# A change to a kernel

A Trainium2 kernel in Tile for eight cores. Each change is traced through the code before it is run; then its result is given, and at the end why.

## The inputs

From the reference program:

~~~python
kernel_name = 'mk_metaformer_d1_conv_nhwc128_321da1'
~~~

The reference program's inputs, by name, type and shape, before any split over the cores:

~~~text
x: bfloat16 [16, 128, 128, 128]
L0_conv_wq: bfloat16 [128, 128]
L0_conv_bq: bfloat16 [128]
L0_conv_wk: bfloat16 [128, 128]
L0_conv_bk: bfloat16 [128]
L0_conv_wv: bfloat16 [128, 128]
L0_conv_bv: bfloat16 [128]
L0_conv_wo: bfloat16 [128, 128]
L0_conv_bo: bfloat16 [128]
L0_conv_gamma: bfloat16 [128]
L0_conv_beta: bfloat16 [128]
L0_ffn_gate_w: bfloat16 [64, 128]
L0_ffn_gate_b: bfloat16 [64]
L0_ffn_weight1: bfloat16 [64, 129, 512]
L0_ffn_weight2: bfloat16 [64, 513, 128]
~~~

## The kernel

This version passes the check below.

~~~python
import numpy as np
from concourse import mybir, bass
from concourse.libnrt import PhysicalAddress
import concourse.replica_groups as rg
ALL = ("core_a", "core_b", "hbm")
P = 128
H = 128
W = 128
E = 64
F32 = mybir.dt.float32
BF = mybir.dt.bfloat16
I32 = mybir.dt.int32
U32 = mybir.dt.uint32
AF = mybir.ActivationFunctionType
OP = mybir.AluOpType
NT = 16384
NG = 16
GH = 8
def input_shard_spec():
    return {
        "x": (ALL, None, None, None),
        "L0_ffn_weight1": (ALL, None, None),
        "L0_ffn_weight2": (ALL, None, None),
    }
def _route(arm, r):
    dst = arm.logical - arm.logical % 8 + r
    ph = rg.logical_to_physical_core_id(dst, node_id_4=arm.node_id_4, trn_type="TRN2")
    pa = PhysicalAddress.from_phys(ph, node_id=arm.node_id_4)
    return pa.pnc, pa.rid, rg.get_dma_mask_from_physical(arm.pa.phys, ph)
def _mask_of(arm, src):
    base = arm.logical - arm.logical % 8
    a = rg.logical_to_physical_core_id(base + src, node_id_4=arm.node_id_4, trn_type="TRN2")
    b = rg.logical_to_physical_core_id(base, node_id_4=arm.node_id_4, trn_type="TRN2")
    return bin(rg.get_dma_mask_from_physical(a, b)).count("1")
def kernel(tc, ins, outs):
    nc = tc.nc
    x, out = ins["x"], outs[0]
    pid = nc.partition_id()
    v, s, g, te, sy = nc.vector, nc.scalar, nc.gpsimd, nc.tensor, nc.sync
    iota_np = np.tile(np.arange(128, dtype=np.float32), (128, 1))
    ident_np = np.eye(128, dtype=np.float32)
    hb = np.arange(128) // 16
    mask_np = np.where(hb[:, None] == hb[None, :], 0.0, -1e30).astype(np.float32)
    off_np = np.zeros((128, 64), np.float32)
    for q in range(8):
        off_np[:64, q * 8:q * 8 + 8] = 16 * q
        off_np[64:, q * 8:q * 8 + 8] = 16 * q + 1
    const_np = np.concatenate([iota_np, ident_np, mask_np, off_np, np.triu(np.ones((128, 128), np.float32), 1)], axis=1)
    const_d = nc.inline_tensor(const_np)
    from contextlib import ExitStack
    with ExitStack() as es:
        cp = es.enter_context(tc.sbuf_pool(name="const", bufs=1))
        big = es.enter_context(tc.sbuf_pool(name="big", bufs=1))
        wk = es.enter_context(tc.sbuf_pool(name="work", bufs=2))
        w1p = es.enter_context(tc.sbuf_pool(name="work1", bufs=1))
        sqp = es.enter_context(tc.sbuf_pool(name="sqp", bufs=3))
        sm = es.enter_context(tc.sbuf_pool(name="small", bufs=2))
        dr = es.enter_context(tc.tile_pool(name="dram", bufs=1, space=bass.MemoryType.DRAM))
        pst = es.enter_context(tc.psum_pool(name="pst", bufs=2))
        psq = es.enter_context(tc.psum_pool(name="psq", bufs=2))
        psl = es.enter_context(tc.psum_pool(name="psl", bufs=1))
        psm = es.enter_context(tc.psum_pool(name="psm", bufs=2))
        X = [big.tile([P, H, W], BF, name=f"X{b}") for b in range(2)]
        xhp = es.enter_context(tc.sbuf_pool(name="xhp", bufs=2))
        XH = [xhp.tile([P, H, W], BF, name=f"XH{b}", tag="xh") for b in range(2)]
        tdram = dr.tile([2 * NT, W], BF, name="tdram")
        land = dr.tile([7, 8, P, 32 * W], BF, name="land")
        for c in range(8):
            sy.dma_start(out=X[0][:, 16 * c:16 * c + 16, :], in_=x[0, :, 16 * c:16 * c + 16, :])
        s.preload_act_table_set("natural_log_exp_and_others")
        cst = cp.tile([P, 576], F32, name="cst")
        s.dma_start(out=cst[:], in_=const_d[:, :])
        iota, identf, hmask, offt = cst[:, 0:128], cst[:, 128:256], cst[:, 256:384], cst[:, 384:448]
        ident = cp.tile([P, P], BF, name="ident")
        v.tensor_copy(ident[:], identf)
        wall = cp.tile([P, 4, P], BF, name="wall")
        for i, n in enumerate(("wq", "wk", "wv", "wo")):
            s.dma_start(out=wall[:, i, :], in_=ins["L0_conv_" + n][:, :])
        gwn = cp.tile([E, W], BF, name="gwn")
        s.dma_start(out=gwn[:], in_=ins["L0_ffn_gate_w"][:, :])
        qk_b = cp.tile([1, 2, P], BF, name="qkb")
        s.dma_start(out=qk_b[:, 0, :], in_=ins["L0_conv_bq"][:].unsqueeze(0))
        s.dma_start(out=qk_b[:, 1, :], in_=ins["L0_conv_bk"][:].unsqueeze(0))
        gb = cp.tile([P, 2, W], BF, name="gb")
        s.dma_start(out=gb[:, 0, :], in_=ins["L0_conv_gamma"][:].partition_broadcast(P))
        s.dma_start(out=gb[:, 1, :], in_=ins["L0_conv_beta"][:].partition_broadcast(P))
        for c in range(8):
            sy.dma_start(out=X[1][:, 16 * c:16 * c + 16, :], in_=x[1, :, 16 * c:16 * c + 16, :])
        b1n = cp.tile([8, 512], BF, name="b1n")
        b2n = cp.tile([8, P], BF, name="b2n")
        s.dma_start(out=b1n[:], in_=ins["L0_ffn_weight1"][:, 128, :])
        s.dma_start(out=b2n[:], in_=ins["L0_ffn_weight2"][:, 512, :])
        wT = cp.tile([P, 3, P], BF, name="wT")
        for j, i in enumerate((0, 1, 3)):
            pt = pst.tile([P, 1024], BF, name="pt")
            te.transpose(pt[:, :P], wall[:, i, :], ident[:])
            v.tensor_copy(wT[:, j, :], pt[:, :P])
        gwT = cp.tile([P, E], BF, name="gwT")
        gmn = cp.tile([E, 1], F32, name="gmn")
        v.tensor_reduce(gmn[:], gwn[:], mybir.AxisListType.X, OP.add)
        v.tensor_scalar(gmn[:], gmn[:], 1.0 / 128, None, OP.mult)
        gwc = cp.tile([E, W], BF, name="gwc")
        v.tensor_scalar(gwc[:], gwn[:], gmn[:], None, OP.subtract)
        pt = pst.tile([P, 1024], BF, name="pt")
        te.transpose(pt[:, :E], gwc[:], ident[:E, :E])
        v.tensor_copy(gwT[:], pt[:, :E])
        b1T = cp.tile([P, 8, 4], F32, name="b1T")
        b2T = cp.tile([P, 8], F32, name="b2T")
        pt = pst.tile([P, 1024], BF, name="pt")
        for j in range(4):
            te.transpose(pt[:, 8 * j:8 * j + 8], b1n[:].rearrange("e (p j) -> e j p", j=4)[:, j, :], ident[:8, :8])
        te.transpose(pt[:, 32:40], b2n[:], ident[:8, :8])
        v.tensor_copy(b1T[:].rearrange("p e j -> p j e"), pt[:, 0:32].rearrange("p (j e) -> p j e", j=4))
        v.tensor_copy(b2T[:], pt[:, 32:40])
        def stats(st, n, eps, tag, pp=P):
            d = sm.tile([pp, n], F32, name="d_" + tag)
            vv = sm.tile([pp, n], F32, name="v_" + tag)
            rs = sm.tile([pp, n], F32, name="r_" + tag)
            mn = sm.tile([pp, n], F32, name="m_" + tag)
            v.tensor_tensor(d[:], st[:, :, 1], st[:, :, 4], OP.subtract)
            v.tensor_tensor(vv[:], st[:, :, 2], st[:, :, 5], OP.add)
            v.scalar_tensor_tensor(d[:], d[:], 32.0, d[:], OP.mult, OP.mult)
            v.tensor_tensor(vv[:], vv[:], d[:], OP.add)
            s.activation(rs[:], vv[:], AF.Ln, bias=epsc[0:pp, eps:eps + 1], scale=1.0 / 128)
            s.activation(rs[:], rs[:], AF.Exp, scale=-0.5)
            v.tensor_tensor(mn[:], st[:, :, 1], st[:, :, 4], OP.add)
            v.scalar_tensor_tensor(mn[:], mn[:], -0.5, rs[:], OP.mult, OP.mult)
            return mn, rs
        a1o = [cp.tile([P, 8, 8], BF, name=f"a1o{b}") for b in range(2)]
        a2o = [cp.tile([P, 8, 8], BF, name=f"a2o{b}") for b in range(2)]
        pland = [cp.tile([P, 8, 520], BF, name=f"pland{b}") for b in range(2)]
        cand = []
        cc = es.enter_context(tc.collective(
            replica_groups=[list(range(8))],
            shared_outs=[land[:]] + [t[:] for t in a1o + a2o + pland], sems=14))
        def send_part(st):
            b, h0 = st // 4, (st % 4) * 32
            for arm in tc.SwitchCoreId([mybir.EngineType.Pool], n=128):
                r = arm.logical % 8
                if r == 0:
                    if st == 0:
                        cc.wait_entry_barrier(synchronizes=[land[:, 0]])
                    cc.wait_inc(cc.sems[st], sum(_mask_of(arm, k) for k in range(1, 8)), acquire=[land[:, st]])
                else:
                    pp, rid, m = _route(arm, 0)
                    cc.remote_dma(land[r - 1, st], X[b][:, h0:h0 + 32, :].rearrange("p h w -> p (h w)"),
                                  remote_sem=cc.sems[st], pid=pp, routing_id=rid, dma_engine_mask=m)
            with tc.If(pid == 0):
                qs = [sy.dma_start(out=out[b, :, h0:h0 + 32, :], in_=X[b][:, h0:h0 + 32, :])]
                for k in range(1, 8):
                    qs.append(sy.dma_start(out=out[2 * k + b, :, h0:h0 + 32, :].rearrange("c h w -> c (h w)"), in_=land[k - 1, st]))
                for n in range(2, 8):
                    tc.add_manual_dep(qs[n].ins, qs[n - 2].ins.name,
                                      mybir.DependencyInfo(mybir.DependencyClass.Sync, mybir.DependencyReason.DATA),
                                      reason="two stores in flight, so that other transfers of this core are not queued behind many")
        epsc = cp.tile([P, 2], F32, name="epsc")
        v.memset(epsc[:, 0:1], 1e-6)
        v.memset(epsc[:, 1:2], 1e-5)
        onec = cp.tile([P, 2], BF, name="onec")
        v.memset(onec[:, 0:1], 1.0)
        v.memset(onec[:, 1:2], 1.0 / 128)
        tri = cp.tile([P, P], BF, name="tri")
        v.tensor_copy(tri[:], cst[:, 448:576])
        S1 = [dict(), dict()]
        def s1_stats(b, q):
            st = sm.tile([P, 16, 6], F32, name="st1")
            for i in range(16):
                v.bn_stats(st[:, i, :], X[b][:, 16 * q + i, :])
            S1[b][q] = stats(st, 16, 0, "a")
        def s1_norm(b, q):
            mn, rs = S1[b][q]
            for i in range(16):
                h = 16 * q + i
                if b == 0 and i % 5 >= 3:
                    s.activation(XH[b][:, h, :], X[b][:, h, :], AF.Identity, bias=mn[:, i:i + 1], scale=rs[:, i:i + 1])
                else:
                    v.tensor_scalar(XH[b][:, h, :], X[b][:, h, :], rs[:, i:i + 1], mn[:, i:i + 1], OP.mult, OP.add)
            g.tensor_tensor(X[b][:, 16 * q:16 * q + 16, :], X[b][:, 16 * q:16 * q + 16, :],
                            gb[:, 1, :].unsqueeze(1).broadcast_to([P, 16, W]), OP.add)
        def s1_gram(b, q):
            if q == 0:
                S1[b]["G"] = psm.tile([P, 512], F32, name="G", tag="st")
            G = S1[b]["G"]
            for k in range(2):
                g0 = 16 * q + 8 * k
                pt = pst.tile([P, 1024], BF, name="pt")
                for i in range(8):
                    te.transpose(pt[:, i * P:(i + 1) * P], XH[b][:, g0 + i, :], ident[:])
                xt = wk.tile([P, 1024], BF, name="xt")
                if b == 1 or k == 1:
                    s.copy(xt[:], pt[:])
                else:
                    v.tensor_copy(xt[:], pt[:])
                for i in range(8):
                    te.matmul(G[:, :P], lhsT=xt[:, i * P:(i + 1) * P], rhs=xt[:, i * P:(i + 1) * P],
                              start=(g0 + i == 0), stop=(g0 + i == H - 1))
        def attn(G):
            Gs = w1p.tile([P, P], BF, name="Gs")
            v.tensor_copy(Gs[:], G[:, :P])
            sp = psm.tile([P, 512], F32, name="sp", tag="st")
            te.matmul(sp[:, 0:P], lhsT=Gs[:], rhs=wT[:, 0, :], start=True, stop=True)
            T1 = w1p.tile([P, P], BF, name="T1")
            v.tensor_copy(T1[:], sp[:, 0:P])
            bqs = sm.tile([1, P], BF, name="bqs")
            v.tensor_scalar(bqs[:], qk_b[:, 0, :], float(NT), None, OP.mult)
            sp = psm.tile([P, 512], F32, name="sp", tag="st")
            te.matmul(sp[:, 0:P], lhsT=T1[:], rhs=wT[:, 1, :], start=True, stop=False)
            te.matmul(sp[:, 0:P], lhsT=bqs[:], rhs=qk_b[:, 1, :], start=False, stop=True)
            am = w1p.tile([P, P], F32, name="am")
            v.tensor_tensor(am[:], sp[:, 0:P], hmask, OP.add)
            nm = sm.tile([P, 1], F32, name="nm")
            v.tensor_reduce(nm[:], am[:], mybir.AxisListType.X, OP.max)
            v.tensor_scalar(nm[:], nm[:], -1.0 / 128, None, OP.mult)
            A = w1p.tile([P, P], F32, name="A")
            zz = sm.tile([P, 1], F32, name="zz")
            s.activation(A[:], am[:], AF.Exp, bias=nm[:], scale=1.0 / 128, accum_out=zz[:])
            v.reciprocal(zz[:], zz[:])
            Ab = w1p.tile([P, P], BF, name="Ab")
            v.tensor_scalar(Ab[:], A[:], zz[:], None, OP.mult)
            sp = psm.tile([P, 512], F32, name="sp", tag="st")
            te.matmul(sp[:, 0:P], lhsT=Ab[:], rhs=wT[:, 2, :], start=True, stop=True)
            U = w1p.tile([P, P], BF, name="U")
            v.tensor_copy(U[:], sp[:, 0:P])
            sp = psm.tile([P, 512], F32, name="sp", tag="st")
            te.matmul(sp[:, 0:P], lhsT=wall[:, 2, :], rhs=U[:], start=True, stop=True)
            MT = wk.tile([P, P], BF, name="MT")
            v.tensor_copy(MT[:], sp[:, 0:P])
            return MT
        def stage2(b, MT, hooks):
            cd = big.tile([P, 136], F32, name=f"cand{b}")
            ci = big.tile([P, 64], U32, name=f"ci{b}")
            cand.append((cd, ci))
            sq, rs2, u, tt, sqt, rs3, SL, LT = {}, {}, {}, {}, {}, {}, {}, {}
            def p0a(i):
                sq[i] = sqp.tile([P, 16, P], BF, name="sq")
                for n in range(4):
                    po = psq.tile([P, 512], F32, name="mm")
                    for k in range(4):
                        te.matmul(po[:, k * P:(k + 1) * P], lhsT=XH[b][:, 16 * i + 4 * n + k, :], rhs=MT[:], start=True, stop=True)
                    s.activation(sq[i][:, 4 * n:4 * n + 4, :].rearrange("p h c -> p (h c)"), po[:], AF.Square, scale=float(128 ** -0.5))
            def tr(i):
                tt[i] = wk.tile([P, 16, P], BF, name="tt")
                sqt[i] = sqp.tile([P, 16, P], BF, name="sqt", tag="sq")
                for n in range(2):
                    pt = pst.tile([P, 1024], BF, name="pt")
                    for k in range(8):
                        te.transpose(pt[:, k * P:(k + 1) * P], X[b][:, 16 * i + 8 * n + k, :], ident[:])
                    v.tensor_copy(tt[i][:, 8 * n:8 * n + 8, :].rearrange("p h c -> p (h c)"), pt[:])
            def sqs(i):
                for n in range(2):
                    s.activation(sqt[i][:, 8 * n:8 * n + 8, :].rearrange("p h c -> p (h c)"),
                                 tt[i][:, 8 * n:8 * n + 8, :].rearrange("p h c -> p (h c)"), AF.Square)
            def p0b(i):
                ss = psm.tile([P, 512], F32, name="ss", tag="st")
                for k in range(16):
                    te.matmul(ss[:, k:k + 1], lhsT=sq[i][:, k, :], rhs=onec[:, 0:1], start=True, stop=True)
                rs2[i] = sm.tile([P, 16], F32, name="rs2")
                s.activation(rs2[i][:], ss[:, 0:16], AF.Ln, bias=epsc[:, 1:2])
                s.activation(rs2[i][:], rs2[i][:], AF.Exp, scale=-0.5)
            def p3a(i):
                SL[i] = w1p.tile([P, 16, E], F32, name="SL")
                for n in range(2):
                    L = psq.tile([P, 512], F32, name="mm")
                    for k in range(8):
                        te.matmul(L[:, k * E:(k + 1) * E], lhsT=tt[i][:, 8 * n + k, :], rhs=gwT[:], start=True, stop=True)
                    v.tensor_tensor(SL[i][:, 8 * n:8 * n + 8, :], L[:].rearrange("p (h e) -> p h e", e=E),
                                    rs3[i][:, 8 * n:8 * n + 8].unsqueeze(2).broadcast_to([P, 8, E]), OP.mult)
                LT[i] = psl.tile([P, 1024], F32, name="LT")
                for k in range(8):
                    te.transpose(LT[i][:, k * P:(k + 1) * P], SL[i][:, 2 * k:2 * k + 2, :].rearrange("p h e -> p (h e)"), identf)
            def p3b(i):
                v.max(cd[:, 8 * i:8 * i + 8], LT[i][:])
                v.max_index(ci[:, 8 * i:8 * i + 8], cd[:, 8 * i:8 * i + 8], LT[i][:])
            def p1(i, ns):
                if 0 in ns:
                    u[i] = wk.tile([P, 16, W], BF, name="u")
                for n in ns:
                    po = psq.tile([P, 512], F32, name="mm")
                    te.matmul(po[:], lhsT=MT[:], rhs=XH[b][:, 16 * i + 4 * n:16 * i + 4 * n + 4, :].rearrange("p h w -> p (h w)"), start=True, stop=True)
                    if b == 1 and n == 1:
                        v.tensor_tensor(u[i][:, 4 * n:4 * n + 4, :], po[:].rearrange("p (h w) -> p h w", w=W),
                                        rs2[i][:, 4 * n:4 * n + 4].unsqueeze(2).broadcast_to([P, 4, W]), OP.mult)
                        continue
                    for k in range(4):
                        s.activation(u[i][:, 4 * n + k, :], po[:, k * P:(k + 1) * P], AF.Copy, scale=rs2[i][:, 4 * n + k:4 * n + k + 1])
                if 3 in ns:
                    g.tensor_tensor(u[i][:], u[i][:], gb[:, 0, :].unsqueeze(1).broadcast_to([P, 16, W]), OP.mult)
            def p2b(i):
                S = psm.tile([P, 512], F32, name="S3", tag="st")
                for z, src in enumerate((tt[i], sqt[i])):
                    for k in range(16):
                        te.matmul(S[:, z * 16 + k:z * 16 + k + 1], lhsT=src[:, k, :], rhs=onec[:, 1:2], start=True, stop=True)
                m3 = sm.tile([P, 2, 16], F32, name="m3")
                v.tensor_copy(m3[:], S[:, 0:32].rearrange("p (z c) -> p z c", z=2))
                q3 = sm.tile([P, 16], F32, name="q3")
                v.tensor_tensor(q3[:], m3[:, 0, :], m3[:, 0, :], OP.mult)
                v.tensor_tensor(q3[:], m3[:, 1, :], q3[:], OP.subtract)
                v.tensor_scalar(q3[:], q3[:], 0.0, None, OP.max)
                rs3[i] = sm.tile([P, 16], F32, name="rs3")
                s.activation(rs3[i][:], q3[:], AF.Ln, bias=epsc[:, 1:2])
                s.activation(rs3[i][:], rs3[i][:], AF.Exp, scale=-0.5)
            def ex(i):
                nq = sm.tile([P, 1], F32, name="nq")
                v.tensor_scalar(nq[:], cd[:, 8 * i:8 * i + 1], -1.0, None, OP.mult)
                ej = w1p.tile([P, 1024], BF, name="ej")
                s.activation(ej[:], LT[i][:], AF.Exp, bias=nq[:], accum_out=cd[:, 128 + i:129 + i])
            def p1b(i):
                xs = X[b][:, 16 * i:16 * i + 16, :]
                v.tensor_tensor(xs, xs, u[i][:], OP.add)
                g.dma_start(out=tdram[b * NT:(b + 1) * NT, :].rearrange("(c h) w -> c h w", c=P)[:, 16 * i:16 * i + 16, :], in_=xs)
                if i % 2 == 1:
                    send_part(4 * b + i // 2)
            def at(f, i, *r):
                if 0 <= i < 8:
                    f(i, *r)
            for it in range(10):
                at(p0a, it)
                if b == 0:
                    at(lambda q: s1_stats(1, q), it)
                at(p0b, it)
                at(p1, it, (0, 1))
                at(p1b, it - 1)
                at(p3a, it - 2)
                at(tr, it - 1)
                at(sqs, it - 1)
                at(p3b, it - 2)
                at(p1, it, (2, 3))
                at(p2b, it - 1)
                at(ex, it - 2)
                if b == 0:
                    at(lambda q: s1_norm(1, q), it - 1)
                    at(lambda q: s1_gram(1, q), it - 1)
                if it in hooks:
                    hooks[it]()
            finish_cand(b)
        def finish_cand(b):
            cd, ci = cand[b]
            hi = sm.tile([P, 64], I32, name="hi")
            lo = sm.tile([P, 64], I32, name="lo")
            cii = ci[:].bitcast(I32)
            v.tensor_scalar(hi[:], cii, 127, 7, OP.bitwise_and, OP.logical_shift_left)
            v.tensor_scalar(lo[:], cii, 7, 1, OP.logical_shift_right, OP.logical_shift_left)
            hf = sm.tile([P, 64], F32, name="hf")
            lf = sm.tile([P, 64], F32, name="lf")
            v.tensor_copy(hf[:], hi[:])
            v.tensor_copy(lf[:], lo[:])
            v.scalar_tensor_tensor(hf[:], hf[:], float(b * NT), offt, OP.add, OP.add)
            v.tensor_tensor(cd[:, 64:128], hf[:], lf[:], OP.add)
        fp = es.enter_context(tc.sbuf_pool(name="ffn", bufs=1))
        scratch = {}
        weights = {}
        def carver(flat, o):
            pos = [o]
            def carve(n, dt):
                m = n if dt == BF else 2 * n
                a = flat[:, pos[0]:pos[0] + m]
                pos[0] += m
                return a if dt == BF else a.bitcast(dt)
            return carve
        def open_scratch(b):
            FB = xhp.tile([P, H, W], BF, name=f"FB{b}", tag="xh")
            flat = FB[:].rearrange("p h w -> p (h w)")
            if b == 0:
                w1 = flat[:, 0:4096].rearrange("p (e h) -> p e h", e=8)
                w2 = flat[:, 4096:8192].rearrange("p (e j o) -> p e j o", e=8, j=4)
                g.dma_start(out=w1, in_=ins["L0_ffn_weight1"][:, 0:128, :].rearrange("e d h -> d e h"))
                g.dma_start(out=w2, in_=ins["L0_ffn_weight2"][:, 0:512, :].rearrange("e (p j) o -> p e j o", j=4))
                weights["w1"], weights["w2"] = w1, w2
            scratch[b] = carver(flat, 8192)
        N6 = 64
        FS = [dict(), dict()]
        def ffn1(b):
            D, carve, cd = FS[b], scratch[b], cand[b][0]
            C = fp.tile([N6, 2, 136], F32, name=f"C{b}")
            v.tensor_copy(C[:, 0, :], cd[0:64, :])
            g.dma_start(out=C[:, 1, :], in_=cd[64:128, :])
            Vc = fp.tile([N6, 128], F32, name="Vc")
            v.tensor_copy(Vc[:].rearrange("p (a k) -> p a k", a=2), C[:, :, 0:64])
            v8 = fp.tile([N6, 8], F32, name=f"v8{b}")
            p8 = fp.tile([N6, 8], U32, name="p8")
            v.max(v8[:], Vc[:])
            v.max_index(p8[:], v8[:], Vc[:])
            pf = fp.tile([N6, 8], F32, name="pf")
            v.tensor_copy(pf[:], p8[:])
            tokc = fp.tile([N6, 128], F32, name="tokc")
            v.tensor_copy(tokc[:].rearrange("p (a k) -> p a k", a=2), C[:, :, 64:128])
            tokf = fp.tile([N6, 8], F32, name=f"tokf{b}")
            for k in range(8):
                jk = sm.tile([N6, 128], F32, name="jk")
                v.scalar_tensor_tensor(jk[:], iota[0:N6], pf[:, k:k + 1], tokc[:], OP.is_equal, OP.mult, accum_out=tokf[:, k:k + 1])
            tokd = fp.tile([N6, 8], U32, name=f"tokd{b}")
            v.tensor_copy(tokd[:], tokf[:])
            gr = carve(1024, BF)[0:N6].rearrange("p (k w) -> p k w", k=8)
            for k in range(8):
                g.indirect_dma_start(out=gr[:, k, :], out_offset=None, in_=tdram[:, :],
                                     in_offset=bass.IndirectOffsetOnAxis(ap=tokd[:, k:k + 1], axis=0))
            n8 = fp.tile([N6, 1], F32, name=f"n8{b}")
            v.tensor_scalar(n8[:], v8[:, 0:1], -1.0, None, OP.mult)
            em = fp.tile([N6, 2, 8], F32, name="em")
            s.activation(em[:], C[:, :, 0:64].rearrange("p a (q k) -> p a q k", k=8)[:, :, :, 0], AF.Exp, bias=n8[:])
            Z = fp.tile([N6, 1], F32, name="Z")
            ej2 = fp.tile([N6, 2, 8], F32, name="ej2")
            v.scalar_tensor_tensor(ej2[:], em[:], 1.0, C[:, :, 128:136], OP.mult, OP.mult, accum_out=Z[:])
            v.reciprocal(Z[:], Z[:])
            tv = fp.tile([N6, 8], F32, name=f"tv{b}")
            s.activation(tv[:], v8[:], AF.Exp, bias=n8[:])
            v.tensor_scalar(tv[:], tv[:], Z[:], None, OP.mult)
            st = fp.tile([N6, 8, 6], F32, name="stg")
            for k in range(8):
                v.bn_stats(st[:, k, :], gr[:, k, :])
            mn, rs = stats(st, 8, 1, "g", N6)
            a8 = fp.tile([N6, 8], F32, name="a8")
            v.tensor_tensor(a8[:], rs[:], tv[:], OP.mult)
            am8 = fp.tile([N6, 8], F32, name="am8")
            bs = fp.tile([N6, 1], F32, name="bs")
            v.scalar_tensor_tensor(am8[:], mn[:], 1.0, tv[:], OP.mult, OP.mult, accum_out=bs[:])
            acc = fp.tile([N6, W], F32, name="acc")
            v.tensor_scalar(acc[:], gr[:, 0, :], a8[:, 0:1], bs[:], OP.mult, OP.add)
            for k in range(1, 8):
                v.scalar_tensor_tensor(acc[:], gr[:, k, :], a8[:, k:k + 1], acc[:], OP.mult, OP.add)
            pb = fp.tile([N6, W], BF, name="pb")
            v.tensor_copy(pb[:], acc[:])
            pt = pst.tile([P, 1024], BF, name="pt")
            te.transpose(pt[:, :N6], pb[:], ident[:N6, :N6])
            a1i = fp.tile([P, 8, 8], BF, name=f"a1i{b}")
            v.tensor_copy(a1i[:], pt[:, :N6].rearrange("p (s e) -> p s e", s=8))
            inc = cc.remote_dma_broadcast_einops(a1o[b][:], a1i[:], remote_sem=cc.sems[8 + b], rearrange="R P S F -> S P R F")
            cc.wait_inc(cc.sems[8 + b], inc, acquire=[a1o[b][:]])
            area1 = carve(1280, F32)
            tkb = area1[0:N6, 0:512].rearrange("p (k s) -> p k s", k=8)
            v.tensor_copy(tkb, tokf[:].unsqueeze(2).broadcast_to([N6, 8, N6]))
            ir = area1[0:N6, 512:1024].rearrange("p (k s) -> p k s", k=8)
            pr = psq.tile([P, 512], F32, name="mm")
            for k in range(8):
                te.matmul(pr[0:N6, k * N6:(k + 1) * N6], lhsT=tkb[:, k, :], rhs=identf[0:N6, 0:N6], start=True, stop=True)
            s.copy(ir, pr[0:N6, :].rearrange("p (k s) -> p k s", k=8))
            EQ = carve(4096, BF)[0:N6].rearrange("p (a k s) -> p a k s", a=8, k=8)
            for k in range(8):
                v.tensor_scalar(EQ[:, k, :, :], ir, tokf[:, k:k + 1], None, OP.is_equal)
            EQd = area1[:, 1024:1280].bitcast(BF)[0:N6].rearrange("p (k s) -> p k s", k=8)
            for k in range(8):
                v.tensor_tensor(EQd[:, k, :], EQ[:, k, k, :], tri[0:N6, 0:N6], OP.mult)
            dp = psm.tile([P, 512], F32, name="dp", tag="st")
            for k in range(8):
                for k2 in range(k):
                    te.matmul(dp[0:N6, k:k + 1], lhsT=EQ[:, k2, k, :], rhs=onec[0:N6, 0:1], start=(k2 == 0), stop=False)
                te.matmul(dp[0:N6, k:k + 1], lhsT=EQd[:, k, :], rhs=onec[0:N6, 0:1], start=(k == 0), stop=True)
            dup = fp.tile([N6, 8], F32, name=f"dup{b}")
            v.tensor_scalar(dup[:], dp[0:N6, 0:8], 32768.0, None, OP.mult)
            D.update(gr=gr, tv=tv, EQ=EQ, dup=dup, tokd=tokd, area1=area1)
        def ffn2(b):
            D = FS[b]
            w1, w2 = weights["w1"], weights["w2"]
            ph = psm.tile([P, 512], F32, name="ph", tag="st")
            for e in range(8):
                for j in range(4):
                    te.matmul(ph[:, (e * 4 + j) * 8:(e * 4 + j) * 8 + 8],
                              lhsT=w1[:, e, :].rearrange("d (p j) -> d j p", j=4)[:, j, :],
                              rhs=a1o[b][:, :, e], start=True, stop=True)
            hs = D["area1"][:, 0:256].rearrange("p (k r) -> p k r", r=8)
            v.tensor_tensor(hs, ph[:, 0:256].rearrange("p (k r) -> p k r", r=8),
                            b1T[:].rearrange("p e j -> p (e j)").unsqueeze(2).broadcast_to([P, 32, 8]), OP.add)
            hg = D["area1"][:, 256:384].bitcast(BF).rearrange("p (k r) -> p k r", r=8)
            ge = s.activation(hg, hs, AF.Gelu)
            pl = s.preload_act_table_set("natural_log_exp_and_others")
            tc.add_manual_dep(pl.ins, ge.ins.name, mybir.DependencyInfo(mybir.DependencyClass.NoSync, mybir.DependencyReason.DATA), reason="table back for exp and ln")
            py = psm.tile([P, 512], F32, name="py", tag="st")
            for e in range(8):
                for j in range(4):
                    te.matmul(py[:, e * 8:e * 8 + 8], lhsT=w2[:, e, j, :], rhs=hg[:, e * 4 + j, :], start=(j == 0), stop=(j == 3))
            a2i = fp.tile([P, 8, 8], BF, name=f"a2i{b}")
            v.tensor_tensor(a2i[:].rearrange("p r e -> p e r"), py[:, 0:64].rearrange("p (e r) -> p e r", e=8),
                            b2T[:].unsqueeze(2).broadcast_to([P, 8, 8]), OP.add)
            inc = cc.remote_dma_broadcast_einops(a2o[b][:], a2i[:], remote_sem=cc.sems[10 + b], rearrange="R P S F -> S P R F")
            cc.wait_inc(cc.sems[10 + b], inc, acquire=[a2o[b][:]])
        def ffn3(b):
            D = FS[b]
            gr, tv, EQ = D["gr"], D["tv"], D["EQ"]
            pt = pst.tile([P, 1024], BF, name="pt")
            te.transpose(pt[:N6, :P], a2o[b][:].rearrange("p s e -> p (s e)"), ident[:])
            ys = fp.tile([N6, P], F32, name="ys")
            v.tensor_copy(ys[:], pt[:N6, :P])
            Vk = D["area1"].bitcast(BF)[0:N6, 0:1024].rearrange("p (k s) -> p k s", k=8)
            for k in range(8):
                v.tensor_scalar(Vk[:, k, :], ys[:], tv[:, k:k + 1], None, OP.mult)
            fin = D["area1"][:, 512:1280].bitcast(BF)[0:N6, 0:1040].rearrange("p (n f) -> p n f", n=2)
            for n in range(2):
                pf2 = psq.tile([P, 512], F32, name="mm")
                for k in range(4):
                    for k2 in range(8):
                        te.matmul(pf2[0:N6, k * P:(k + 1) * P], lhsT=EQ[:, k2, 4 * n + k, :], rhs=Vk[:, k2, :], start=(k2 == 0), stop=(k2 == 7))
                v.tensor_tensor(fin[:, n, 0:512], pf2[0:N6, :], gr[:, 4 * n:4 * n + 4, :].rearrange("p k w -> p (k w)"), OP.add)
            th = fp.tile([N6, 2, 8], I32, name="th")
            v.tensor_scalar(th[:, 0, :], D["tokd"][:].bitcast(I32), 7, None, OP.logical_shift_right)
            v.tensor_scalar(th[:, 1, :], D["tokd"][:].bitcast(I32), 127, None, OP.bitwise_and)
            thf = fp.tile([N6, 2, 8], F32, name="thf")
            v.tensor_copy(thf[:], th[:])
            v.tensor_tensor(thf[:, 0, :], thf[:, 0, :], D["dup"][:], OP.max)
            for n in range(2):
                v.tensor_copy(fin[:, n, 512:520].rearrange("p (a k) -> p a k", a=2), thf[:, :, 4 * n:4 * n + 4])
            for arm in tc.SwitchCoreId([mybir.EngineType.Pool], n=128):
                r = arm.logical % 8
                if r == 0:
                    cc.wait_inc(cc.sems[12 + b], 2 * sum(_mask_of(arm, k) for k in range(1, 8)), acquire=[pland[b][:, 0:7, :]])
                else:
                    pp, rid, m = _route(arm, 0)
                    for n in range(2):
                        cc.remote_dma(pland[b][64 * n:64 * n + 64, r - 1, :], fin[:, n, :], remote_sem=cc.sems[12 + b],
                                      pid=pp, routing_id=rid, dma_engine_mask=m)
            for n in range(2):
                g.dma_start(out=pland[b][64 * n:64 * n + 64, 7, :], in_=fin[:, n, :])
        orows = out[:, :, :, :].rearrange("b c h w -> (b c h) w")
        def scatter(b, ks):
            with tc.If(pid == 0):
                idx = fp.tile([P, 8, 4], U32, name=f"idx{b}")
                for k in ks:
                    hl = pland[b][:, (k + 7) % 8, 512:520]
                    ihl = sm.tile([P, 4], F32, name="ihl")
                    v.tensor_scalar(ihl[:], hl[:, 0:4], 128.0, float(k * 2 * NT), OP.mult, OP.add)
                    v.tensor_tensor(idx[:, k, :], ihl[:], hl[:, 4:8], OP.add)
                for k in ks:
                    for j in range(4):
                        q = g.indirect_dma_start(out=orows, out_offset=bass.IndirectOffsetOnAxis(ap=idx[:, k, j:j + 1], axis=0),
                                                 in_=pland[b][:, (k + 7) % 8, j * W:(j + 1) * W], in_offset=None, oob_is_err=False)
                        tc.declare_no_dep(q.ins, group="scatter", reason="rows of distinct tokens")
                        tc.add_to_no_dep_group("scatter", q.ins)
        ms = {"engines": {mybir.EngineType.PE, mybir.EngineType.Activation, mybir.EngineType.DVE}}
        with tc.manual_schedule(**ms):
            for q in range(9):
                if q < 8:
                    s1_stats(0, q)
                if q > 0:
                    s1_norm(0, q - 1)
                    s1_gram(0, q - 1)
            MT = attn(S1[0]["G"])
            stage2(0, MT, {})
        open_scratch(0)
        with tc.manual_schedule(**ms):
            MT = attn(S1[1]["G"])
            stage2(1, MT, {1: lambda: ffn1(0), 5: lambda: ffn2(0), 8: lambda: ffn3(0)})
        open_scratch(1)
        ffn1(1)
        scatter(0, range(8))
        ffn2(1)
        ffn3(1)
        scatter(1, range(8))
~~~

## The check

Each version is built for the chip and then run in the instruction-level simulator with its race detector on. The run must end, and the outputs must be finite and agree with the reference within bounds. A version can fail by a data race, a semaphore race, a deadlock, NaN or inf, wrong values, a read of memory that it has not written, or a refusal by the build. The simulator fills memory that was never written with NaN and refuses most reads of bytes that still belong to an earlier tile. Tile gives a tile its slot at its first write; tiles of one tag take their slots in the order in which the code first writes them, while other ready work may be reordered; a deadlock over slots is found when the kernel is built. The race detector takes semaphore waits and drains, with what follows from them, as order. Queue order serves between TensorE's matmuls and transposes, except in the row-tile case below; on another engine it does not order a compute instruction's write after an earlier compute instruction's read, whatever the distance. It also counts as data races, when nothing orders them, two engines on one PSUM bank and 32-partition quadrant, reads included; two matmuls from different row tiles of one tiling mode into one bank and quadrant; and two Pool instructions in which different Q7 cores both read or both write the same 16 partitions, the cores being counted from each operand's start partition. A wait on an engine's compute instruction covers its earlier compute instructions. Most reads of SBUF or PSUM bytes last written under another tensor's name are refused, padding included.

## Change 1, to the kernel above

~~~diff
--- before.py
+++ after.py
@@ -59,6 +59,7 @@
         pst = es.enter_context(tc.psum_pool(name="pst", bufs=2))
         psq = es.enter_context(tc.psum_pool(name="psq", bufs=2))
         psl = es.enter_context(tc.psum_pool(name="psl", bufs=1))
+        psL = psq
         psm = es.enter_context(tc.psum_pool(name="psm", bufs=2))
         X = [big.tile([P, H, W], BF, name=f"X{b}") for b in range(2)]
         xhp = es.enter_context(tc.sbuf_pool(name="xhp", bufs=2))
@@ -162,16 +163,18 @@
         tri = cp.tile([P, P], BF, name="tri")
         v.tensor_copy(tri[:], cst[:, 448:576])
         S1 = [dict(), dict()]
-        def s1_stats(b, q):
+        def s1_bn(b, q):
             st = sm.tile([P, 16, 6], F32, name="st1")
             for i in range(16):
                 v.bn_stats(st[:, i, :], X[b][:, 16 * q + i, :])
-            S1[b][q] = stats(st, 16, 0, "a")
+            S1[b][q] = st
+        def s1_stats(b, q):
+            S1[b][q] = stats(S1[b][q], 16, 0, "a")
         def s1_norm(b, q):
             mn, rs = S1[b][q]
             for i in range(16):
                 h = 16 * q + i
-                if b == 0 and i % 5 >= 3:
+                if b == 0 and i % 9 >= 4:
                     s.activation(XH[b][:, h, :], X[b][:, h, :], AF.Identity, bias=mn[:, i:i + 1], scale=rs[:, i:i + 1])
                 else:
                     v.tensor_scalar(XH[b][:, h, :], X[b][:, h, :], rs[:, i:i + 1], mn[:, i:i + 1], OP.mult, OP.add)
@@ -187,7 +190,7 @@
                 for i in range(8):
                     te.transpose(pt[:, i * P:(i + 1) * P], XH[b][:, g0 + i, :], ident[:])
                 xt = wk.tile([P, 1024], BF, name="xt")
-                if b == 1 or k == 1:
+                if True:
                     s.copy(xt[:], pt[:])
                 else:
                     v.tensor_copy(xt[:], pt[:])
@@ -230,7 +233,7 @@
             cd = big.tile([P, 136], F32, name=f"cand{b}")
             ci = big.tile([P, 64], U32, name=f"ci{b}")
             cand.append((cd, ci))
-            sq, rs2, u, tt, sqt, rs3, SL, LT = {}, {}, {}, {}, {}, {}, {}, {}
+            sq, rs2, u, tt, sqt, rs3, SL, LT, Lq = {}, {}, {}, {}, {}, {}, {}, {}, {}
             def p0a(i):
                 sq[i] = sqp.tile([P, 16, P], BF, name="sq")
                 for n in range(4):
@@ -257,14 +260,19 @@
                 rs2[i] = sm.tile([P, 16], F32, name="rs2")
                 s.activation(rs2[i][:], ss[:, 0:16], AF.Ln, bias=epsc[:, 1:2])
                 s.activation(rs2[i][:], rs2[i][:], AF.Exp, scale=-0.5)
-            def p3a(i):
+            def p3l(i):
+                Lq[i] = []
+                for n in range(2):
+                    L = psL.tile([P, 512], F32, name="L", tag="mm")
+                    Lq[i].append(L)
+                    for k in range(8):
+                        te.matmul(L[:, k * E:(k + 1) * E], lhsT=tt[i][:, 8 * n + k, :], rhs=gwT[:], start=True, stop=True)
+            def p3s(i):
                 SL[i] = w1p.tile([P, 16, E], F32, name="SL")
                 for n in range(2):
-                    L = psq.tile([P, 512], F32, name="mm")
-                    for k in range(8):
-                        te.matmul(L[:, k * E:(k + 1) * E], lhsT=tt[i][:, 8 * n + k, :], rhs=gwT[:], start=True, stop=True)
-                    v.tensor_tensor(SL[i][:, 8 * n:8 * n + 8, :], L[:].rearrange("p (h e) -> p h e", e=E),
+                    v.tensor_tensor(SL[i][:, 8 * n:8 * n + 8, :], Lq[i][n][:].rearrange("p (h e) -> p h e", e=E),
                                     rs3[i][:, 8 * n:8 * n + 8].unsqueeze(2).broadcast_to([P, 8, E]), OP.mult)
+            def p3t(i):
                 LT[i] = psl.tile([P, 1024], F32, name="LT")
                 for k in range(8):
                     te.transpose(LT[i][:, k * P:(k + 1) * P], SL[i][:, 2 * k:2 * k + 2, :].rearrange("p h e -> p (h e)"), identf)
@@ -277,7 +285,7 @@
                 for n in ns:
                     po = psq.tile([P, 512], F32, name="mm")
                     te.matmul(po[:], lhsT=MT[:], rhs=XH[b][:, 16 * i + 4 * n:16 * i + 4 * n + 4, :].rearrange("p h w -> p (h w)"), start=True, stop=True)
-                    if b == 1 and n == 1:
+                    if b == 1 and n % 2 == 1:
                         v.tensor_tensor(u[i][:, 4 * n:4 * n + 4, :], po[:].rearrange("p (h w) -> p h w", w=W),
                                         rs2[i][:, 4 * n:4 * n + 4].unsqueeze(2).broadcast_to([P, 4, W]), OP.mult)
                         continue
@@ -314,22 +322,27 @@
                 if 0 <= i < 8:
                     f(i, *r)
             for it in range(10):
+                if b == 0:
+                    at(lambda q: s1_bn(1, q), it)
                 at(p0a, it)
+                at(p3l, it - 2)
+                at(p0b, it)
+                if b == 0:
+                    at(lambda q: s1_gram(1, q), it - 2)
+                at(p1, it, (0, 1, 2))
+                at(p1b, it - 1)
+                at(p3s, it - 2)
+                at(tr, it - 1)
+                at(p1, it, (3,))
+                at(p3t, it - 2)
+                at(sqs, it - 1)
+                at(p3b, it - 2)
                 if b == 0:
                     at(lambda q: s1_stats(1, q), it)
-                at(p0b, it)
-                at(p1, it, (0, 1))
-                at(p1b, it - 1)
-                at(p3a, it - 2)
-                at(tr, it - 1)
-                at(sqs, it - 1)
-                at(p3b, it - 2)
-                at(p1, it, (2, 3))
                 at(p2b, it - 1)
                 at(ex, it - 2)
                 if b == 0:
                     at(lambda q: s1_norm(1, q), it - 1)
-                    at(lambda q: s1_gram(1, q), it - 1)
                 if it in hooks:
                     hooks[it]()
             finish_cand(b)
@@ -526,12 +539,16 @@
                         tc.add_to_no_dep_group("scatter", q.ins)
         ms = {"engines": {mybir.EngineType.PE, mybir.EngineType.Activation, mybir.EngineType.DVE}}
         with tc.manual_schedule(**ms):
+            s1_bn(0, 0)
             for q in range(9):
                 if q < 8:
                     s1_stats(0, q)
+                if q < 7:
+                    s1_bn(0, q + 1)
                 if q > 0:
-                    s1_norm(0, q - 1)
                     s1_gram(0, q - 1)
+                if q < 8:
+                    s1_norm(0, q)
             MT = attn(S1[0]["G"])
             stage2(0, MT, {})
         open_scratch(0)
~~~

### Trace

1. The hunks, in order.
 - `psL = psq`: an alias, no new pool or bank.
 - `s1_stats` is split into `s1_bn` (tile `st1`, pool `sm`, 2 slots) and `s1_stats` (tiles `d_a`, `v_a`, `r_a`, `m_a`). `S1[b][q]` holds first the tile, then the pair.
 - `s1_norm`: for `b == 0` the ScalarE rows become `i % 9 >= 4`.
 - `s1_gram`: `xt` is always copied by `s.copy`.
 - `Lq` is added. `p3a` becomes `p3l` (matmuls into two tiles `L`, tag `mm`), `p3s` (VectorE multiply into `SL`) and `p3t` (transposes into `LT`).
 - `p1`: for `b == 1`, n = 1 and now n = 3 go to VectorE.
 - The `stage2` loop is reordered; `p1` is split (0,1,2) and (3,), and `s1_gram(1, ·)` lags by 2.
 - The first phase is reordered, with `s1_bn` one ahead.

2. The bn/stats split, first phase. Before the loop, bn(0) fills `st1` slot 0. At q=0: stats(0) reads it, bn(1) takes slot 1, norm(0). At q=1: stats(1), bn(2) takes slot 0 (its last reader was stats(0)), gram(0), norm(1). At q=4: stats(4), bn(5), gram(3), norm(4). At q=7: stats(7), no bn, gram(6), norm(7). At q=8: gram(7) only. Every `mn, rs = S1[b][q]` follows the stats call that stores the pair, and every gram follows its norm. Closed by `if q < 7: s1_bn(0, q + 1)`.

3. Same split in `stage2(0)`. At it=0: bn(1,0), then stats(1,0). At it=1: bn(1,1), stats(1,1), norm(1,0). At it=2: bn(1,2), gram(1,0), stats(1,2), norm(1,1). At it=9: gram(1,7), whose norm was made at it=8. `r_a` and `m_a` of it-1 are live while those of it are written; two slots hold both, and those of it-2 were last read by norm at it-1. All 128 rows reach the gram, with `start` at row 0 and `stop` at row 127.

4. `G` for b=1 is now opened at it=2 in `psm`, tag `st`. From then on one of two slots serves `ss` and `S3` in turn. PE writes `ss`, ScalarE reads it in `p0b`, later PE writes `S3`, VectorE reads it in `p2b`. No second `st` tile is open beside `G` at a time that needs a third. This closes.

5. The `i % 9 >= 4` rows are 4..8 and 13..15; the `else` arm covers the rest, so each row of `XH` is written once. `s.copy(xt[:], pt[:])` is a ScalarE read of PSUM into SBUF, which the Trainium skill's PSUM page allows. The n = 3 form of `p1` has the same shapes as n = 1: `po` as [P,4,128] against `rs2[i][:, 12:16]`. Only one tensor input is in PSUM. These close.

6. PSUM space. `pst` 2 × 2 KiB is 2 banks, `psq` tag `mm` 2 banks, `psl` 4 KiB is 2 banks, `psm` tag `st` 2 banks: 8 of 8. `L` is named "L" with `tag="mm"`, and the other psq tiles carry `name="mm"`. If the default tag were the Python variable, `po`, `L`, `pr` and `pf2` would have taken 8 banks in `psq` alone before the change, which could not be built; so the name is the tag and `L` shares the two `mm` slots. Space does not grow.

7. Lifetimes in those two slots. In `p3l`, both trips of `for n in range(2)` write an `L`, so `L0` and `L1` take both `mm` slots. Their only readers are the two `v.tensor_tensor(SL[i]..., Lq[i][n][:]...)` of `p3s`. Between them the loop has `at(p1, it, (0, 1, 2))`, which writes three `po` tiles of tag `mm`. Question: can `po` for n=0 get a slot before `p3s` runs?
 It cannot: both slots are still owed a read. PE must wait at that matmul until VectorE has executed the first half of `p3s`. Whether that is only a stall depends on what VectorE has ahead of `p3s`.

8. b=0, it=2. VectorE order from the code: bn(1,2), [p1 gives VectorE nothing, since `b == 1 and n % 2 == 1` is false], the `p1b(1)` add, `p3s(0)`. The add needs `u[1]`, finished by Pool from `p1(1)` of the previous iteration. `p3s(0)` needs `L0`, `L1` (PE, already issued before `p1(2)`) and `rs3[0]` (made by `p2b(0)` at it=1). None of these needs `p1(2)`. ScalarE work before `p1(2)` is the squares, Ln/Exp and the `xt` copies, all fed by PE work ahead of the blocked matmul. So VectorE reaches `p3s(0)`, frees the slots, and `p1(2)` proceeds. The middle trip it=5 is the same. At it=8 and 9 `p1` is skipped by `0 <= i < 8`. For b=0 there is a stall and no cycle.

9. b=1, it=0 and it=1: `p3l(it-2)` is skipped, so `p1` finds the slots free once ScalarE has read the `p0a` tiles. At it=1, n=1 on VectorE reads its own `po` and passes.
 At it=2: PE issues `p0a(2)`, `p3l(0)` (slots: `L0`, `L1`), `p0b(2)`, then `p1(2)` n=0, which needs a slot. VectorE's code order is: `p1(2)` n=1 `v.tensor_tensor(u[i][:, 4:8, :], po[:]...)`, then the add of `p1b(1)`, then `p3s(0)`. The n=1 multiply needs the `po` of n=1, whose matmul is behind n=0's on PE and in the same tag's order. n=0's matmul needs the slot of `L0`, which only `p3s(0)` on VectorE frees. `p3s(0)` stands after the n=1 multiply on VectorE.
 The cycle: VectorE n=1 multiply → PE n=1 matmul → PE n=0 matmul (slot) → VectorE `p3s(0)` → VectorE n=1 multiply.

10. Could VectorE run `p3s(0)` first? Both stages run under `with tc.manual_schedule(**ms)` with `ms` naming PE, Activation and DVE. The code writes the software pipeline by hand, so those three engines are taken to keep the code's order. If the scheduler were free on VectorE, `p3s(0)` would be ready and could pass ahead. The name and the engine set speak against that. In the passing code, `p3a` wrote each `L` and read it straight away, with no `p1` between, so no such cycle existed there.

11. Remaining places. `tt` has 2 slots: `p3l(it-2)` reads `tt[it-2]` before `tr(it-1)` at the same it writes the other. `SL` has one slot: `p3s(it-2)` follows the transposes of it-3. `LT` has one slot: `p3t(it-2)` follows `ex(it-3)`. `u` has 2 slots: `u[it]` is opened while `u[it-1]` waits for `p1b(it-1)`, and `u[it-2]` was read at it-1. The `sq` order of `p0a` and `tr` is unchanged. No unwritten read appears in these.

12. Weighing. The slot cycle of step 9 is met at b=1, it=2 on every schedule that keeps VectorE's order, and a slot deadlock is found at build, before anything runs. No other fault was found. The forecast is a deadlock over the two `mm` slots, the doubt being only how strictly the manual schedule binds VectorE.

Verdict before the run: it deadlocks (chance of passing: 7 in 100).

### Result

The version deadlocked.

~~~text
concourse.bass_interp.DeadlockException: Deadlock detected!
Tile FB0_3589 (needed by I-3590, InstDMACopy from kernel.py::379) is waiting for a slot of tag 'xh' of pool 'xhp' (bufs=2); all of that tag's slots are held by XH0_139, XH1_140.
Tile mm_1342 (needed by I-1343, InstMatmult from kernel.py::287) is waiting for a slot of tag 'mm' (without tag= or offset=, a tile's tag is its name) of pool 'psq' (bufs=2); all of that tag's slots are held by L_1264, L_1273.
If the tiles on a line above must be live at the same time, raise bufs= for their tag or give some of them another tag.
Core 0, ins I-1344, InstActivation from kernel.py::293 deadlocked waiting for instruction I-1343, InstMatmult from kernel.py::287 to complete in instruction I-1344
Core 0, ins I-1345, InstActivation from kernel.py::293 deadlocked waiting for instruction I-1343, InstMatmult from kernel.py::287 to complete in instruction I-1345
Core 0, ins I-1345, InstActivation from kernel.py::293 deadlocked waiting for instruction I-1344, InstActivation from kernel.py::293 to start in instruction I-1345
Core 0, ins I-1346, InstActivation from kernel.py::293 deadlocked waiting for instruction I-1345, InstActivation from kernel.py::293 to start in instruction I-1346
Core 0, ins I-1347, InstActivation from kernel.py::293 deadlocked waiting 
~~~

## Trying a fix

The message says that `mm_1342`, needed by I-1343, cannot get an `mm` slot in `psq` because `L_1264` and `L_1273` hold both. Counting from `L_1273` through its 8 matmuls, `p0b`, `s1_gram` and tile `u` makes `mm_1342` the n=0 `po` of `p1(2)` at b=0, it=2; `FB0_3589` is traced later. Only `p3s(0)` frees the slots, yet the change placed it behind `p1` and `p1b(1)`. There i=1 also calls `send_part(0)`, whose control blocks likely join the manual order between engines: I-1343 before them, `p3s(0)` after. The cut message does not show that link. At b=1 the VectorE half of `p1` closes the cycle directly. A repair must run both reads of `L` before any later `mm` tile; moving `p3s` ahead of `p1` serves both, and PSUM has no spare bank.

~~~diff
--- before.py
+++ after.py
@@ -330,7 +330,7 @@
                 if b == 0:
                     at(lambda q: s1_gram(1, q), it - 2)
+                at(p3s, it - 2)
                 at(p1, it, (0, 1, 2))
                 at(p1b, it - 1)
-                at(p3s, it - 2)
                 at(tr, it - 1)
                 at(p1, it, (3,))
~~~

`p3s(it - 2)` needs only the `L` tiles, the earlier `rs3` and the single `SL` slot, whose transposes ran one iteration before. All precede `p1`, so no `mm` tile is held across `p1` or the control blocks. `SL` now lives across them, but its next writer comes one iteration later. Pools and PSUM stay at 8 banks. The `st` order with `G` opened at it=2 remains the main place for a hidden second fault, and recounting finds two slots enough. Chance of passing: 88 in 100.

The patched version passed the check.

The run fits the reading that here no `mm` tile of `p1` may need a slot while both `L` wait for a read placed behind it and behind the control blocks or the VectorE half of `p1`. The patch cures the fault for the check; it was not run on a chip. The link through `send_part(0)` remains a guess at lines left out. "both reads of `L` before any later `mm` tile" is too strong: one read frees a slot, which later `mm` tiles can use in turn. Putting `p3l` after `p1` would also take `p1` out from between the halves.

## Why change 1 failed

The deciding rule comes from the check's slot rule and the message: a tile gets a slot at its first write, and only once an earlier holder of that slot is released. In the passing kernel `p3a` read each `L` straight after writing it, so no `po` was opened between the two.

On a chip. The build stops while the instructions are being ordered, so no program exists and nothing reaches a chip.

The trace in hindsight. Step 7 decided it: both `mm` slots are owed a read when `po` asks for one. Step 8 is false where it says "For b=0 there is a stall and no cycle". It listed VectorE's work and left out `send_part(0)` inside `p1b(1)`. Step 12 ("met at b=1, it=2") places the failure a stage late. The cycle of step 9 was not reached, so the failing run does not test it.

Step 10 guessed how strictly `manual_schedule` binds. The result shows that `p3s(0)` did not go ahead, but not which rule held it; the patched version passes whichever it was. Step 6's inference that the name is the tag is confirmed by the message.

To carry over. When a produce-and-consume step under `manual_schedule` is split, count the slots of its tag that stay unread between the halves. If they fill bufs, any other first write of that tag placed between them in the code can deadlock, even where the per-engine queues seem to show only a stall.
